# A change to a kernel

A Trainium2 kernel in raw Bass for eight cores. Each change is traced through the code before it is run; then its result is given, and at the end why.

## The inputs

From the reference program:

~~~python
kernel_name = 'mk_seq_preln_d1_jaxref_1024_10f608'
def setup_inputs(seed: int = 0):
    np.random.seed(seed)
    _w = jnp.asarray
    def _L0_attn_setup():
        import jax, jax.numpy as jnp
        import numpy as np
        DIM = 1024
        HEADS = 16
        DHEAD = 64
        INNER = HEADS * DHEAD
        B, N = (1, 2048)
        ROPE_BASE = 10000.0
        LN_EPS = 1e-05
        def rope_tables(seq_len, d, dtype):
            theta = 1.0 / ROPE_BASE ** (jnp.arange(0, d, 2, dtype=dtype) / d)
            pos = jnp.arange(seq_len, dtype=dtype)
            freqs = pos[:, None] * theta[None, :]
            emb = jnp.concatenate([freqs, freqs], axis=-1)
            return (jnp.cos(emb), jnp.sin(emb))
        def apply_rotary(x, cos, sin):
            x1, x2 = (x[..., ::2], x[..., 1::2])
            x_rot = jnp.stack([-x2, x1], axis=-1).reshape(x.shape)
            return x * cos + x_rot * sin
        key = jax.random.key(seed)
        ks = jax.random.split(key, 6)
        x = jax.random.normal(ks[0], (B, N, DIM), dtype=jnp.float32)
        gamma = jnp.ones((DIM,), dtype=jnp.float32)
        Wq = jax.random.normal(ks[1], (DIM, INNER), dtype=jnp.float32) * 0.02
        Wkv = jax.random.normal(ks[2], (DIM, 2 * INNER), dtype=jnp.float32) * 0.02
        W_bilinear = jnp.eye(DHEAD, dtype=jnp.float32)[None] + jax.random.normal(ks[3], (HEADS, DHEAD, DHEAD), dtype=jnp.float32) * 0.02
        Wo = jax.random.normal(ks[4], (INNER, DIM), dtype=jnp.float32) * 0.02
        return {'x': x, 'gamma': gamma, 'Wq': Wq, 'Wkv': Wkv, 'W_bilinear': W_bilinear, 'Wo': Wo}
    _L0_attn_in = _L0_attn_setup()
    def _L0_ffn_setup():
        import jax, jax.numpy as jnp
        import numpy as np
        B, S, D, H, E, K = (4, 1024, 1024, 2048, 8, 2)
        key = jax.random.key(seed)
        ks = jax.random.split(key, 5)
        s = 0.02
        return {'x': jax.random.normal(ks[0], (B, S, D), jnp.float32), 'W1': jax.random.normal(ks[1], (E, H, D), jnp.float32) * s, 'b1': jnp.zeros((E, H), jnp.float32), 'W2': jax.random.normal(ks[2], (E, D, H), jnp.float32) * s, 'b2': jnp.zeros((E, D), jnp.float32), 'Wg': jax.random.normal(ks[3], (E, D), jnp.float32) * s, 'bg': jnp.zeros((E,), jnp.float32)}
    _L0_ffn_in = _L0_ffn_setup()
    _d = {
        "L0_attn_x": _L0_attn_in["x"],
        "L0_attn_gamma": _L0_attn_in["gamma"],
        "L0_attn_Wq": _L0_attn_in["Wq"],
        "L0_attn_Wkv": _L0_attn_in["Wkv"],
        "L0_attn_W_bilinear": _L0_attn_in["W_bilinear"],
        "L0_attn_Wo": _L0_attn_in["Wo"],
        "L0_ffn_W1": _L0_ffn_in["W1"],
        "L0_ffn_b1": _L0_ffn_in["b1"],
        "L0_ffn_W2": _L0_ffn_in["W2"],
        "L0_ffn_b2": _L0_ffn_in["b2"],
        "L0_ffn_Wg": _L0_ffn_in["Wg"],
        "L0_ffn_bg": _L0_ffn_in["bg"],
    }
    _x0 = _d["L0_attn_x"]
    _d["L0_attn_x"] = jax.random.normal(jax.random.fold_in(jax.random.key(seed), 1), (4, 4096, 1024), dtype=_x0.dtype)
    del _x0
    return _d
~~~

## The kernel

This version passes the check below. Parts that the changes do not touch are left out, as marked.

~~~python
import itertools
import numpy as np
import ml_dtypes
from contextlib import ExitStack
import concourse.bass as bass
import concourse.mybir as mybir
from concourse.bass_utils import run_bass_kernel_spmd
F32 = mybir.dt.float32
BF16 = mybir.dt.bfloat16
U32 = mybir.dt.uint32
AF = mybir.ActivationFunctionType
ALU = mybir.AluOpType
AX = mybir.AxisListType
SEQ = 4096
OWN = 2048
D = 1024
# ... lines 17 to 29 left out
VT = 384
SBUF_BYTES = 207 * 1024
class Arena:
    def __init__(self, nc, st):
        self.words = SBUF_BYTES // 4
        self.t = st.enter_context(nc.sbuf_tensor("arena", [128, self.words], F32))
        self.off = 0
        self.marks = []
    def _alloc(self, bytes_pp):
        off = (self.off + 63) // 64 * 64
        assert off + bytes_pp <= SBUF_BYTES, f"arena overflow: {off}+{bytes_pp}"
        self.off = off + bytes_pp
        return off
    def f32(self, cols, rows=128):
        off = self._alloc(cols * 4)
        return self.t[0:rows, off // 4: off // 4 + cols]
    def bf16(self, cols, rows=128):
        off = self._alloc(cols * 2 + (cols * 2) % 4)
        nw = (cols * 2 + 3) // 4
        return self.t[0:rows, off // 4: off // 4 + nw].bitcast(BF16)[:, 0:cols]
    def u32(self, cols):
        return self.f32(cols).bitcast(U32)
    def mark(self):
        self.marks.append(self.off)
    def reset(self):
        self.off = self.marks.pop()
# ... lines 56 to 62 left out
def build_nc():
# ... lines 64 to 67 left out
    wq = dt("wq", [D, D], F32, kind="ExternalInput").ap()
# ... lines 69 to 91 left out
    with ExitStack() as st:
        S = Sems(nc, st)
        A = Arena(nc, st)
        PB = st.enter_context(nc.psum_tensor("PB", [128, 4096], F32))
        pb = [PB[:, i * 512:(i + 1) * 512] for i in range(8)]
        pbT = PB[:, 3584:4096].bitcast(BF16)
        pbU = [PB[:, 3072:3584].bitcast(BF16), pbT]
        pbV = [PB[:, 0:512].bitcast(BF16), PB[:, 512:1024].bitcast(BF16)]
        c_ident = A.bf16(128)
        c_rot = A.bf16(128)
        c_ones128b = A.bf16(128)
        c_onesrow = A.f32(128, rows=1)
        c_wbt = A.bf16(H * DH)
        c_b1 = A.f32(NEXP * (HID // 128))
        c_wg = A.bf16(8 * NEXP)
        c_bg = A.f32(NEXP, rows=1)
        c_identf = A.f32(128)
        c_iota = A.f32(40)
        c_tok = A.u32(16)
        c_tri = A.bf16(128)
        c_gamma = A.f32(8)
        c_eps = A.f32(1)
        c_eps2 = A.f32(1)
# ... lines 115 to 123 stand in the diff
        a_sin = A.bf16(SEQ)
        a_wk = A.bf16(D)
        a_wq = A.bf16(D)
        a_wv = A.bf16(2 * D)
        a_raw = [A.bf16(512) for _ in range(3)]
        a_t1 = [A.bf16(512) for _ in range(3)]
        a_t2 = A.bf16(512)
        a_qr = [A.bf16(512) for _ in range(2)]
# ... lines 132 to 137 stand in the diff
        a_kT = [A.bf16(SEQ) for _ in range(2)]
        a_qT = [A.bf16(OWN) for _ in range(2)]
        v_off = A.off
        a_v = [A.bf16(32 * VT) for _ in range(2)]
        v_end = A.off
        A.off = max(A.off, base + 133 * 1024)
        a_xnT = A.bf16(8 * SEQ).rearrange("p (d t) -> p d t", t=SEQ)
        ao_off = base + 148 * 1024
        assert A.off <= SBUF_BYTES, A.off
        A.off = ao_off
        a_aoT = A.bf16(8 * OWN)
        A.off = p_off
        n_xn = [A.bf16(D) for _ in range(4)]
        n_x = [A.f32(D)]
        assert A.off <= p_off + NP * 2048
        A.off = v_off + 32 * VT * 2
        n_x += [A.f32(D) for _ in range(5)]
        assert A.off <= v_end
        def ones_of(g):
            return a_v[g].rearrange("p (b f) -> p b f", f=192)[:, :, 64:128]
        def values_of(g, i):
            return a_v[g][:, 2 * i * VT:(2 * i + 2) * VT].rearrange(
                "p (b k f) -> p b k f", k=3, f=64)[:, :, 0:3:2, :]
        def units_of(q):
            if q == 0:
                for c in range(8):
                    yield "k", c
                    if c < 4:
# ... lines 166 to 207 stand in the diff
            for kind, i in units_of(q):
                unit_no[q, kind, i] = len(unit_no)
                if kind in "kq":
                    raw_of[len(raw_no)] = (q, kind, i)
# ... lines 212 to 222 stand in the diff
            u = unit_no[q, kind, i]
            bank = pb[6 + u % 2]
            if piece == 0 and u >= 2:
                e.wait_ge(S["fe"], u - 1)
            if kind in "kq":
                w = a_wk if kind == "k" else a_wq
                if piece == 0 and i == 0:
# ... lines 230 to 246 stand in the diff
                                 start=(d == 0), stop=(d == 7))
            elif kind in "rs":
                src = (q, "k" if kind == "r" else "q", i)
                e.wait_ge(S["fe"], unit_no[src] + 1)
                r = e.matmul(bank, c_rot, a_raw[raw_no[src] % 3], start=True, stop=True)
            elif kind == "b":
                e.wait_ge(S["qr"], 4 * q + i + 1)
                e.wait_ge(S["wbs"], 1)
                for hp in range(2):
                    r = e.matmul(bank[hp * 64:hp * 64 + 64, :],
                                 c_wbt[hp * 64:hp * 64 + 64,
                                       (2 * q + hp) * 64:(2 * q + hp + 1) * 64],
                                 a_qr[i % 2][hp * 64:hp * 64 + 64, :], start=True, stop=True)
            elif kind == "n":
                if i < 2:
                    e.wait_ge(S["sqk"], 8 * q + 4 * i + 4)
                else:
                    e.wait_ge(S["sqq"], 4 * q + 4)
                for c in range(4):
                    r = e.matmul(bank[32 * c:32 * c + 32, :], c_ones128b[:, 0:32],
                                 (a_sqq if i == 2 else a_sqk)[c], start=True, stop=True)
            elif kind == "t":
                e.wait_ge(S["km"], q + 1)
                e.transpose(bank[0:1, 0:128], s_nm[:, 3:4], c_identf)
                r = e.transpose(bank[0:1, 128:256], s_nm[:, 2:3], c_identf)
            else:
                e.wait_ge(S["bch"], 10 * q + 10)
                r = e.matmul(bank[:, 0:1], c_onesrow, s_bv[0:1, 10:11], start=True, stop=True)
            if last:
# ... lines 276 to 282 stand in the diff
            g = group_of(q)
            if q % 2 and q < 7 or q == 0:
                e.wait_ge(S["wv"], 16 * (g + 1))
                w3 = a_wv.rearrange("p (d f) -> p d f", d=8)
                e.tensor_tensor(out=w3, in0=w3,
                                in1=c_gamma.unsqueeze(2).broadcast_to((128, 8, 256)),
                                op=ALU.mult).then_inc(S["wvs"], 1)
        def unit_dve(e, q, kind, i):
            u = unit_no[q, kind, i]
            bank = pb[6 + u % 2]
            e.wait_ge(S["fu"], u + 1)
            toks = slice(i * 512, (i + 1) * 512)
            if kind in "kq":
                n = raw_no[q, kind, i]
                if n >= 3:
                    pq, pk, pi = raw_of[n - 3]
                    e.wait_ge(S["fu"], unit_no[pq, "r" if pk == "k" else "s", pi] + 1)
                e.tensor_copy(a_raw[n % 3], bank).then_inc(S["fe"], 1)
                e.wait_ge(S["fe"], u + 1)
                if n == 0:
                    e.wait_ge(S["tcos"], 16)
                e.tensor_tensor(out=a_t1[n % 3], in0=a_raw[n % 3], in1=a_cos[:, toks],
                                op=ALU.mult).then_inc(S["t1"], 1)
            elif kind in "rs":
# ... lines 307 to 309 left out
                e.tensor_tensor(out=a_t2, in0=bank, in1=a_sin[:, toks],
                                op=ALU.mult).then_inc(S["fe"], 1)
                e.wait_ge(S["fe"], u + 1)
                e.wait_ge(S["t1"], n + 1)
                if kind == "r":
# ... lines 315 to 319 left out
                    if i >= 4:
                        e.wait_ge(S["fu"], unit_no[q, "n", 0] + 1)
                    elif q:
                        e.wait_ge(S["fu"], unit_no[q - 1, "n", 1] + 1)
                    e.tensor_tensor(out=a_sqk[i % 4], in0=a_kT[q % 2][:, toks],
                                    in1=a_kT[q % 2][:, toks], op=ALU.mult).then_inc(S["sqk"], 1)
                else:
                    if 4 * q + i >= 2:
                        pq, pi = (4 * q + i - 2) // 4, (4 * q + i - 2) % 4
                        e.wait_ge(S["fu"], unit_no[pq, "b", pi] + 1)
                    e.tensor_tensor(out=a_qr[i % 2], in0=a_t1[n % 3], in1=a_t2,
                                    op=ALU.add).then_inc(S["qr"], 1)
            elif kind == "v":
                g = group_of(q)
                if g >= 2 and i in (0, 8):
                    e.wait_ge(S["av"], 128 * (2 * g - 2))
                if g == 1 and i == 0:
                    e.wait_ge(S["ap"], 32)
                    e.memset(ones_of(1), 1.0)
                e.tensor_copy(values_of(g % 2, i), bank.rearrange(
                    "p (b k f) -> p b k f", k=2, f=64)).then_inc(S["fe"], 1)
            elif kind == "b":
                if q >= 2 and i == 0:
                    e.wait_ge(S["sim"], 128 * (q - 1))
                e.tensor_copy(a_qT[q % 2][:, toks], bank).then_inc(S["fe"], 1)
                e.wait_ge(S["fe"], u + 1)
                if q:
                    e.wait_ge(S["fu"], unit_no[q - 1, "n", 2] + 1)
                e.tensor_tensor(out=a_sqq[i], in0=a_qT[q % 2][:, toks], in1=a_qT[q % 2][:, toks],
                                op=ALU.mult).then_inc(S["sqq"], 1)
            elif kind == "n":
                if q:
                    e.wait_ge(S["fu"], unit_no[q - 1, "t", 0] + 1)
                e.tensor_reduce(s_nm[:, i:i + 1], bank, axis=AX.X, op=ALU.max).then_inc(S["fe"], 1)
                if i == last_n[q]:
                    e.wait_ge(S["fe"], u + 1)
                    e.tensor_tensor(out=s_nm[:, 3:4], in0=s_nm[:, 0:1], in1=s_nm[:, 1:2],
                                    op=ALU.max).then_inc(S["km"], 1)
            elif kind == "t":
                shift_dve(e, q, u, bank)
            else:
                e.tensor_copy(s_bias[:, q:q + 1], bank[:, 0:1]).then_inc(S["fe"], 1)
        def shift_dve(e, q, u, bank):
            def v(k):
                return s_bv[0:1, k:k + 1]
            e.tensor_reduce(s_bv[0:1, 0:2], bank[0:1, 0:256].rearrange("p (k t) -> p k t", k=2),
                            axis=AX.X, op=ALU.max).then_inc(S["fe"], 1)
            e.wait_ge(S["fe"], u + 1)
            e.tensor_tensor(out=v(2), in0=v(0), in1=v(1), op=ALU.mult).then_inc(S["bch"], 1)
# ... lines 369 to 373 left out
                            scalar2=None, op0=ALU.add).then_inc(S["bch"], 1)
            for k in range(2):
                y, done = v(4 + 3 * k), 10 * q + 3 + 3 * k
                e.wait_ge(S["bch"], done)
                e.reciprocal(v(5 + 3 * k), y).then_inc(S["bch"], 1)
                e.wait_ge(S["bch"], done + 1)
                e.scalar_tensor_tensor(out=v(6 + 3 * k), in0=v(5 + 3 * k), scalar=v(2), in1=y,
                                       op0=ALU.mult, op1=ALU.add).then_inc(S["bch"], 1)
                e.wait_ge(S["bch"], done + 2)
                e.tensor_scalar(out=v(7 + 3 * k), in0=v(6 + 3 * k),
                                scalar1=0.5 if k == 0 else -0.5,
                                scalar2=0.0 if k == 0 else SHIFT, op0=ALU.mult,
                                op1=ALU.add).then_inc(S["bch"], 1)
            e.wait_ge(S["bch"], 10 * q + 9)
            e.tensor_copy(v(11), v(10)).then_inc(S["bch"], 1)
# ... lines 389 to 420 stand in the diff
                         in_=PB[:, (t % 4) * 512:(t % 4 + 1) * 512].bitcast(BF16).rearrange(
                             "p (d c) -> p d c", d=8), func=AF.Copy).then_inc(S["xt"], 1)
        def lift_pe(e, t):
            e.wait_ge(S["ap"], t + 1)
            if t >= 4:
                e.wait_ge(S["xt"], t - 3)
            for d in range(8):
                r = e.transpose(
# ... lines 429 to 471 stand in the diff
        def begin_act(e):
# ... lines 473 to 487 stand in the diff
                    e.wait_ge(S["ap"], t - NX + 1)
                e.dma_start(out=n_x[t % NX], in_=x_roll[t * 128:(t + 1) * 128, :]).then_inc(
                    S[f"x{t % NX}"], 16)
        def const_act(e):
            e.dma_start(out=c_ident, in_=identb[:]).then_inc(S["c_ident"], 16)
            e.dma_start(out=c_rot, in_=rotmat[:]).then_inc(S["cs"], 16)
            e.dma_start(out=c_gamma, in_=gamma[:]).then_inc(S["cs"], 16)
            e.dma_start(out=c_ones128b, in_=ones128b[:]).then_inc(S["cs"], 16)
            e.dma_start(out=c_onesrow, in_=onesrow_f[:]).then_inc(S["cs"], 16)
            e.dma_start(out=c_identf, in_=identf[:]).then_inc(S["cs"], 16)
            e.dma_start(out=c_bg, in_=bg[:]).then_inc(S["cs"], 16)
            e.dma_start(out=c_b1, in_=b1c[:]).then_inc(S["cs"], 16)
            e.dma_start(out=c_iota, in_=iotas[:]).then_inc(S["cs"], 16)
            e.dma_start(out=c_tok, in_=toks[:]).then_inc(S["cs"], 16)
            e.dma_start(out=c_tri, in_=trib[:]).then_inc(S["cs"], 16)
            e.dma_start(out=a_cos, in_=costab[:]).then_inc(S["tcos"], 16)
            e.dma_start(out=a_sin, in_=sintab[:]).then_inc(S["tsin"], 16)
# ... lines 505 to 526 stand in the diff
        def scores_pe(e, n):
            p, qc, js = n // 128, n // 32 % 4, n % 32
            if n >= 2:
                e.wait_ge(S["exp"], n - 1)
            if n % 128 == 0:
                e.wait_ge(S["fe"], unit_no[p, "b", 3] + 1)
                e.wait_ge(S["kt"], 8 * p + 8)
            for hp in range(2):
                r = e.matmul(pb[(n % 2) * 2 + hp],
                             a_kT[p % 2][hp * 64:(hp + 1) * 64, js * 128:(js + 1) * 128],
                             a_qT[p % 2][hp * 64:(hp + 1) * 64, qc * 512:(qc + 1) * 512],
                             start=True, stop=True)
            r.then_inc(S["sim"], 1)
# ... lines 540 to 549 stand in the diff
                v0 = js * VT + p % 2 * 192 + hp * 64
                r = e.matmul(pb[4 + hp], a_v[p // 2 % 2][:, v0:v0 + 128],
                             a_p[n % NP][:, hp * 512:(hp + 1) * 512],
                             start=(js == 0), stop=(js == 31))
            r.then_inc(S["av"], 1)
        def values_at(s):
            for c in (s // 32 - 1, s // 32):
                for j in range(32):
                    if c >= 0 and c < 32 and c * 32 + late(j) == s:
                        yield c * 32 + j
        def attn_pe(e):
            for p in range(NPAIR):
                fill = pieces_of(p + 1) if p < 7 else iter(())
                for off in range(128):
                    n = p * 128 + off
# ... lines 565 to 572 stand in the diff
                    values_pe(e, k)
        def attn_act(e):
            e.preload_act_table(AF.Exp)
            for n in range(1024):
                p = n // 128
                if n % 128 == 0:
                    e.wait_ge(S["fe"], unit_no[p, "z", 0] + 1)
                e.wait_ge(S["sim"], n + 1)
                if n >= NP:
# ... lines 582 to 592 stand in the diff
                    e.wait_ge(S["fu"], unit_no[7, "z", 0] + 1)
            else:
# ... lines 595 to 605 stand in the diff
                    weights_dve(e, p + 1)
# ... lines 607 to 625 stand in the diff
            e.wait_ge(S["ao0"], 16 * 14)
            e.wait_ge(S["ao1"], 16 * 14)
            for p in range(7):
                e.dma_start(out=a_aoT[:, p * OWN:(p + 1) * OWN], in_=aod[p]).then_inc(
                    S["aol"], 16)
        def warm_burst(e, n=24):
            for _ in range(n):
                e.matmul(pb[7][0:1, :], c_ones128b[0:1, 0:1], c_wbt[0:1, 0:512],
                         start=True, stop=True)
        with nc.Block("attn") as blk:
            def sp(e):
                begin_sp(e)
                attn_sp(e)
            def pool(e):
                e.dma_start(out=c_wbt, in_=wbt2[:]).then_inc(S["wbt"], 16)
                weights_pool(e, 0)
# ... lines 642 to 660 left out
        assert A.off == base
# ... lines 662 to 665 left out
        b_off = A.off
        f_w1[1] = A.bf16(8 * HID)
        f_w2[1] = A.bf16(16 * D)
        c_off = A.off
# ... lines 670 to 674 left out
        f_y = [A.f32(D) for _ in range(NY)]
        f_b2 = [A.f32(D) for _ in range(2)]
        f_tok = [A.u32(NJ) for _ in range(2)]
        f_wsel = [A.f32(NJ) for _ in range(2)]
# ... lines 679 to 692 left out
        f_du = [A.u32(16) for _ in range(2)]
        f_cnt = A.f32(2)
        f_flag = A.u32(1)
        f_st = [A.f32(12) for _ in range(2)]
        f_mv = [A.f32(2) for _ in range(2)]
        f_sd = [A.f32(2) for _ in range(2)]
        end_off = A.off
        A.off = b_off
# ... lines 701 to 704 left out
        f_tT = [A.bf16(D) for _ in range(2)]
        assert A.off <= c_off
        A.off = c_off
        r_x = [A.f32(D) for _ in range(4)]
        assert A.off <= ao_off and end_off - 4096 >= ao_off + 2 * 8 * OWN or True
        A.off = b_off + 33280
        g_lnT = A.bf16(8 * OWN)
        g_res = [A.f32(D) for _ in range(16)]
        assert A.off <= SBUF_BYTES, A.off
# ... lines 714 to 716 left out
        A.off = max(A.off, end_off)
        g_comb = A.f32(128)
        g_comb2 = A.f32(128)
        assert A.off <= SBUF_BYTES, A.off
        tok4 = f_ix.rearrange("p (m e) -> p m e", e=8)
        mx3 = f_mx.rearrange("p (m e) -> p m e", e=8)
        def oproj_pe(e, m):
            for oh in range(2):
# ... lines 725 to 727 left out
                for c in range(8):
                    r = e.matmul(pb[n % 4],
# ... lines 730 to 741 left out
        def gate_pe(e, m):
# ... lines 743 to 745 left out
            for d in range(8):
                e.matmul(pb[4][:, m * 8:(m + 1) * 8], f_tT[m % 2][:, d * 128:(d + 1) * 128],
                         c_wg[:, d * 8:(d + 1) * 8], start=(d == 0), stop=False)
            e.matmul(pb[4][:, m * 8:(m + 1) * 8], c_onesrow, c_bg, start=False,
                     stop=True).then_inc(S["gate"], 1)
        def place_pe(e, g):
# ... lines 752 to 754 left out
            po = pb[5][:, g * 32:(g + 1) * 32]
# ... lines 756 to 760 left out
            for t in range(3):
                m = 4 * g + t
                r = e.matmul(pb[5][:, (m + 1) * 8:(g + 1) * 32].rearrange(
# ... lines 764 to 766 left out
            if g == 3:
                for m in range(16):
                    r = e.matmul(pb[5][:, 128:136], c_ones128b, f_ms[:, m * 8:(m + 1) * 8],
# ... lines 770 to 785 left out
        def res_dve(e, m):
            e.wait_ge(S[f"rx{m % 4}"], 16 * (m // 4 + 1))
            for oh in range(2):
                n = m * 2 + oh
                e.wait_ge(S["omm"], n + 1)
                e.tensor_tensor(out=r_x[m % 4][:, oh * 512:(oh + 1) * 512],
                                in0=r_x[m % 4][:, oh * 512:(oh + 1) * 512],
                                in1=pb[n % 4], op=ALU.add).then_inc(S["oev"], 1)
            for oh in range(2):
                e.wait_ge(S["oev"], m * 2 + oh + 1)
                e.bn_stats(f_st[m % 2][:, oh * 6:oh * 6 + 6],
# ... lines 797 to 800 left out
            e.bn_aggr(f_mv[m % 2], f_st[m % 2]).then_inc(S["lag"], 1)
        def apply_dve(e, m):
            e.wait_ge(S["lsq"], m + 1)
            e.reciprocal(f_sd[m % 2][:, 1:2], f_sd[m % 2][:, 0:1]).then_inc(S["lrc"], 1)
            e.wait_ge(S["lrc"], m + 1)
            e.tensor_scalar(out=f_xr[:, m, 0:D], in0=r_x[m % 4], scalar1=f_mv[m % 2][:, 0:1],
                            scalar2=f_sd[m % 2][:, 1:2], op0=ALU.subtract,
                            op1=ALU.mult).then_inc(S["lap"], 1)
        def top_dve(e, m):
            sl = slice(m * 8, (m + 1) * 8)
            e.wait_ge(S["gate"], m + 1)
            e.tensor_copy(f_lg[:, sl], pb[4][:, sl]).then_inc(S["glg"], 1)
# ... lines 813 to 820 left out
        def choose_dve(e, g):
            m0, c0 = 4 * g, 32 * g
            csl = slice(c0, c0 + 32)
# ... lines 824 to 837 left out
        def weigh_dve(e, g):
            m0 = 4 * g
            w1c, w2c = slice(m0, m0 + 4), slice(16 + m0, 20 + m0)
# ... lines 841 to 844 left out
            e.reciprocal(f_w[:, w1c], f_ex[:, m0:m0 + 4]).then_inc(S["gw"], 1)
            e.wait_ge(S["gw"], 4 * g + 2)
            e.tensor_tensor(out=f_w[:, w2c], in0=f_w[:, w1c], in1=f_dl[:, m0:m0 + 4],
                            op=ALU.mult).then_inc(S["gw"], 1)
# ... lines 849 to 853 left out
        def place_dve(e, g):
            m0, csl = 4 * g, slice(32 * g, 32 * g + 32)
            e.wait_ge(S["gpl"], g + 1)
            e.tensor_tensor(out=f_p2, in0=pb[5][:, csl], in1=c_iota[:, 8:40],
                            op=ALU.add).then_inc(S["gps"], 1)
            e.wait_ge(S["gps"], g + 1)
            for k, mk in enumerate((f_m1, f_m2)):
                n = g * 2 + k
                e.tensor_tensor(out=f_pr, in0=f_p2, in1=mk[:, csl], op=ALU.mult).then_inc(
# ... lines 863 to 869 left out
        def count_dve(e):
            e.wait_ge(S["gpl"], 4)
            e.tensor_reduce(f_cnt[:, 0:1], pb[5][:, 128:136], axis=AX.X, op=ALU.max).then_inc(
# ... lines 873 to 895 left out
        def pre_act(e):
            for s in range(16 + 8):
                if s == 0 or (s >= 8 and s % 4 == 0 and s < 16):
                    e.preload_act_table(AF.Sqrt)
                if s < 16:
# ... lines 901 to 903 left out
                    e.activation(out=f_sd[s % 2][:, 0:1], in_=f_mv[s % 2][:, 1:2], func=AF.Sqrt,
                                 bias=c_eps).then_inc(S["lsq"], 1)
                if 2 <= s < 18:
# ... lines 907 to 910 left out
                    e.activation(out=f_tT[m % 2], in_=pbU[m % 2], func=AF.Copy).then_inc(
# ... lines 912 to 929 left out
        def pre_pool(e):
# ... lines 931 to 933 left out
            e.wait_ge(S["fill"], 16 * NEXP)
# ... lines 935 to 1002 left out
        def turn_slots_act(e, ex, j):
# ... lines 1004 to 1007 left out
            e.activation(out=f_xT.rearrange("p (d c) -> p d c", d=8)[
                :, :, j * 128:(j + 1) * 128],
                in_=pbV[k % 2].rearrange("p (d c) -> p d c", d=8),
                func=AF.Copy).then_inc(S["xev"], 1)
        def slots_act(e):
            for j in range(NJ):
                turn_slots_act(e, 0, j)
            for ex in range(NEXP):
                for g in range(2):
                    for hf in range(16):
# ... lines 1018 to 1021 left out
                        e.activation(out=f_hT[:, hf * CAP + g * HC:hf * CAP + (g + 1) * HC],
                                     in_=pb[n % 4][:, 0:HC], func=AF.Relu,
                                     bias=c_b1[:, ex * 16 + hf:ex * 16 + hf + 1]).then_inc(
# ... lines 1025 to 1027 left out
        def slots_pe(e):
            for j in range(NJ):
                turn_slots_pe(e, 0, j)
            for ex in range(NEXP):
# ... lines 1032 to 1034 left out
                for g in range(2):
                    for hf in range(16):
# ... lines 1037 to 1039 left out
                        for d in range(8):
                            r = e.matmul(
                                pb[n % 4][:, 0:HC],
# ... lines 1043 to 1047 left out
                for j in range(NJ):
                    e.wait_ge(S["h"], ex * 32 + (16 if (j + 1) * 128 <= HC else 32))
                    for oh in range(2):
# ... lines 1051 to 1053 left out
                        for hf in range(16):
                            r = e.matmul(
                                pb[4 + k % 4],
# ... lines 1057 to 1060 left out
                    if ex + 1 < NEXP:
# ... lines 1062 to 1064 left out
                        elif j in (2, 3):
                            turn_slots_pe(e, ex + 1, 2 * j - 3)
                            turn_slots_pe(e, ex + 1, 2 * j - 2)
        def slots_dve(e):
            for ex in range(NEXP):
# ... lines 1070 to 1074 left out
                e.scalar_tensor_tensor(out=f_wtmp, in0=f_rowt[:, :, 1], scalar=float(ex),
                                       in1=f_rowt[:, :, 2], op0=ALU.is_equal,
                                       op1=ALU.mult).then_inc(S["wt"], 1)
# ... lines 1078 to 1081 left out
                for j in range(NJ):
# ... lines 1083 to 1085 left out
                    for oh in range(2):
                        k = t * 2 + oh
                        e.wait_ge(S["ymm"], k + 1)
                        e.tensor_tensor(out=f_y[t % NY][:, oh * 512:(oh + 1) * 512],
                                        in0=f_b2[ex % 2][:, oh * 512:(oh + 1) * 512],
                                        in1=pb[4 + k % 4], op=ALU.add).then_inc(S["ya"], 1)
                    e.wait_ge(S["wsel"], ex + 1)
                    e.wait_ge(S["ya"], 2 * t + 2)
                    e.tensor_scalar(out=f_y[t % NY], in0=f_y[t % NY],
                                    scalar1=f_wsel[ex % 2][:, j:j + 1], scalar2=None,
                                    op0=ALU.mult).then_inc(S["yb"], 1)
# ... lines 1097 to 1120 left out
        def dense_act(e):
            for ex in range(NEXP):
                for tc in range(4):
                    for hf in range(16):
# ... lines 1125 to 1128 left out
                        e.activation(out=g_hT[:, hf * 512:(hf + 1) * 512], in_=pb[hf % 4],
                                     func=AF.Relu,
                                     bias=c_b1[:, ex * 16 + hf:ex * 16 + hf + 1]).then_inc(
                                         S["dh"], 1)
        def dense_pe(e):
# ... lines 1134 to 1141 left out
            for ex in range(NEXP):
# ... lines 1143 to 1146 left out
                for tc in range(4):
                    for hf in range(16):
# ... lines 1149 to 1151 left out
                        elif n == 0:
                            e.wait_ge(S["dlev"], 16)
                        for d in range(8):
                            r = e.matmul(
                                pb[hf % 4],
# ... lines 1157 to 1163 left out
                    elif tc == 0:
                        e.wait_ge(S["wa2"], 16)
                    for m4 in range(4):
                        m = tc * 4 + m4
                        for oh in range(2):
# ... lines 1169 to 1172 left out
                            for hf in range(16):
                                r = e.matmul(
                                    pb[b],
# ... lines 1176 to 1179 left out
        def dense_dve(e):
# ... lines 1181 to 1183 left out
            e.tensor_tensor(out=by_tile(g_comb), in0=by_tile(f_m1), in1=w1b, op=ALU.mult)
            e.tensor_tensor(out=by_tile(g_comb2), in0=by_tile(f_m2), in1=w2b,
                            op=ALU.mult).then_inc(S["dc"], 1)
# ... lines 1187 to 1196 left out
            for ex in range(NEXP):
                for m in range(16):
                    for oh in range(2):
# ... lines 1200 to 1207 left out
                        e.tensor_tensor(out=g_t[:, oh * 512:(oh + 1) * 512],
                                        in0=g_b2[ex % 2][:, oh * 512:(oh + 1) * 512],
                                        in1=pb[4 + (m * 2 + oh) % 4],
                                        op=ALU.add).then_inc(S["dyb"], 1)
                        e.wait_ge(S["dyb"], k + 1)
                        e.scalar_tensor_tensor(
# ... lines 1214 to 1217 left out
                            op0=ALU.mult, op1=ALU.add).then_inc(S["dyev"], 1)
# ... lines 1219 to 1263 left out
def _host_constants():
# ... lines 1265 to 1276 left out
    return dict(costab=bf(cosfm), sintab=bf(sinfm), identb=bf(identb),
                rotmat=bf(rot), ones128b=bf(np.ones((128, 128), np.float32)),
                onesrow_f=np.ones((1, 128), np.float32),
# ... lines 1280 to 1285 left out
                trib=bf(np.triu(np.ones((128, 128), np.float32), 1)))
# ... lines 1287 to 1291 left out
def make_in_maps(L0_attn_x, L0_attn_gamma, L0_attn_Wq, L0_attn_Wkv, L0_attn_W_bilinear,
                 L0_attn_Wo, L0_ffn_W1, L0_ffn_b1, L0_ffn_W2, L0_ffn_b2, L0_ffn_Wg,
                 L0_ffn_bg):
    C = np.ascontiguousarray
    x = np.asarray(L0_attn_x, dtype=np.float32)
    consts = _host_constants()
    A = np.asarray(L0_attn_W_bilinear, np.float32).transpose(0, 2, 1)
    wb_half = C(A.transpose(1, 0, 2).reshape(64, H * DH))
    wbt2 = np.concatenate([wb_half, wb_half], axis=0)
    shared = dict(
        gamma=C(np.asarray(L0_attn_gamma, np.float32).reshape(8, 128).T),
        wq=C(np.asarray(L0_attn_Wq, np.float32)),
# ... lines 1304 to 1322 left out
    for core in range(8):
# ... lines 1324 to 1328 left out
        own_sl = slice(o * OWN, (o + 1) * OWN)
        oth_sl = slice((1 - o) * OWN, (2 - o) * OWN)
# ... lines 1331 to 1344 left out
    for core in range(8):
# ... lines 1346 to 1348 left out
~~~

## The check

Each version is built for the chip and then run in the instruction-level simulator with its race detector on. The run must end, and the outputs must be finite and agree with the reference within bounds. A version can fail by a data race, a semaphore race, a deadlock, NaN or inf, wrong values, a read of memory that it has not written, or a refusal by the build. The simulator fills memory that was never written with NaN and refuses most reads of bytes that still belong to an earlier tile.

## Change 1, to the kernel above

~~~diff
--- before.py
+++ after.py
@@ -115,9 +115,9 @@
         s_bias = A.f32(NPAIR)
         s_nm = A.f32(4)
         s_bv = A.f32(16, rows=1)
-        n_st = [A.f32(12) for _ in range(2)]
-        n_mv = [A.f32(2) for _ in range(2)]
-        n_rs = [A.f32(3) for _ in range(2)]
+        n_st = [A.f32(12) for _ in range(4)]
+        n_mv = [A.f32(2) for _ in range(4)]
+        n_rs = [A.f32(3) for _ in range(4)]
         A.mark()
         base = A.off
         a_cos = A.bf16(SEQ)
@@ -132,6 +132,7 @@
         a_sqk = [A.bf16(512) for _ in range(4)]
         a_sqq = [A.bf16(512) for _ in range(4)]
         a_rec = A.f32(512)
+        a_av = A.f32(512)
         a_ao = [A.bf16(512) for _ in range(2)]
         p_off = A.off
         a_p = [A.bf16(1024) for _ in range(NP)]
@@ -166,42 +167,38 @@
                         yield "q", c
                     if c == 4:
                         yield "n", 0
-                    yield "v", 2 * c
                     yield "r", c
                     if c < 4:
                         yield "s", c
-                    yield "v", 2 * c + 1
-                    if c < 4:
                         yield "b", c
                     if c == 5:
                         yield "n", 2
                 yield "n", 1
-            else:
-                v0 = 0 if q % 2 else 8
-                for c in range(8):
-                    yield "k", c
-                    if c:
-                        yield "r", c - 1
-                    if q < 7:
-                        yield "v", v0 + c
-                    if c == 4:
-                        yield "n", 0
-                yield "q", 0
-                yield "r", 7
-                yield "q", 1
-                yield "s", 0
-                yield "n", 1
-                yield "q", 2
-                yield "s", 1
-                yield "b", 0
-                yield "q", 3
-                yield "s", 2
-                yield "b", 1
-                yield "s", 3
-                yield "b", 2
-                yield "b", 3
-                yield "n", 2
+                yield "t", 0
+                yield "z", 0
+                return
+            v0 = 0 if q % 2 else 8
+            v = [("v", v0 + c) for c in range(8 if q < 7 else 0)]
+            yield from (("q", 0), ("q", 1), ("s", 0), ("q", 2), ("s", 1), ("b", 0), ("q", 3),
+                        ("s", 2), ("b", 1), ("k", 0), ("s", 3), ("b", 2))
+            for c in range(1, 8):
+                yield "k", c
+                yield "r", c - 1
+                if c == 1:
+                    yield "b", 3
+                if c == 2:
+                    yield "n", 2
+                if c == 4:
+                    yield "n", 0
+                if c % 2:
+                    yield from v[c // 2:c // 2 + 1]
+            yield from v[4:5]
+            yield "r", 7
+            yield from v[5:6]
+            yield "n", 1
+            yield from v[6:7]
             yield "t", 0
+            yield from v[7:8]
             yield "z", 0
         unit_no, raw_no, raw_of, last_n = {}, {}, {}, {}
         for q in range(NPAIR):
@@ -212,11 +209,19 @@
                     raw_no[q, kind, i] = len(raw_no)
                 if kind == "n":
                     last_n[q] = i
+        def pieces_in(kind):
+            return 8 if kind in "kqv" else 1
         def pieces_of(q):
             for kind, i in units_of(q):
-                n = 4 if kind in "kqv" else 1
-                for piece in range(n):
-                    yield kind, i, piece, piece == n - 1
+                for piece in range(pieces_in(kind)):
+                    yield kind, i, piece, piece == pieces_in(kind) - 1
+        def piece_count(q):
+            return sum(1 for _ in pieces_of(q))
+        def pieces_due(q, off):
+            if off < FIRST:
+                return 0
+            n, span = piece_count(q), 128 - FIRST
+            return (off - FIRST + 1) * n // span - (off - FIRST) * n // span
         def group_of(q):
             return (q + 1) // 2
         def piece_pe(e, q, kind, i, piece, last):
@@ -230,17 +235,15 @@
                     e.wait_ge(S["wsc"], 2 * q + 2)
                 if piece == 0 and q == 0:
                     e.wait_ge(S["xt"], 4 * i + 4)
-                for d in (2 * piece, 2 * piece + 1):
-                    r = e.matmul(bank, w[:, d * 128:(d + 1) * 128],
-                                 a_xnT[:, d, i * 512:(i + 1) * 512], start=(d == 0), stop=(d == 7))
+                r = e.matmul(bank, w[:, piece * 128:(piece + 1) * 128],
+                             a_xnT[:, piece, i * 512:(i + 1) * 512],
+                             start=(piece == 0), stop=(piece == 7))
             elif kind == "v":
                 g = group_of(q)
-                tile, half = 2 * i + piece // 2, piece % 2
+                tile = 2 * i + piece // 4
                 if piece == 0 and i in (0, 8):
                     e.wait_ge(S["wvs"], g + 1)
-                if piece == 0 and q == 0:
-                    e.wait_ge(S["xt"], 2 * i + 2)
-                for d in range(4 * half, 4 * half + 4):
+                for d in (piece % 4 * 2, piece % 4 * 2 + 1):
                     r = e.matmul(bank[:, (tile % 2) * 256:(tile % 2 + 1) * 256],
                                  a_xnT[:, d, tile * 128:(tile + 1) * 128],
                                  a_wv[:, d * 256:(d + 1) * 256],
@@ -276,7 +279,7 @@
                 r.then_inc(S["fu"], 1)
         def weights_dve(e, q):
             gam = c_gamma.unsqueeze(2).broadcast_to((128, 8, 128))
-            for k, (w, name) in enumerate(((a_wk, "wk"), (a_wq, "wq"))):
+            for k, (w, name) in enumerate(((a_wq, "wq"), (a_wk, "wk"))):
                 e.wait_ge(S[name], 16 * (q + 1))
                 w3 = w.rearrange("p (d f) -> p d f", d=8)
                 e.tensor_tensor(out=w3, in0=w3, in1=gam, op=ALU.mult).then_inc(S["wsc"], 1)
@@ -389,32 +392,32 @@
         NX = 6
         def norm_dve(e, t):
             e.wait_ge(S[f"x{t % NX}"], 16 * (t // NX + 1))
-            e.bn_stats(n_st[t % 2][:, 0:6], n_x[t % NX][:, 0:512])
-            e.bn_stats(n_st[t % 2][:, 6:12], n_x[t % NX][:, 512:1024]).then_inc(S["nst"], 1)
+            e.bn_stats(n_st[t % 4][:, 0:6], n_x[t % NX][:, 0:512])
+            e.bn_stats(n_st[t % 4][:, 6:12], n_x[t % NX][:, 512:1024]).then_inc(S["nst"], 1)
             e.wait_ge(S["nst"], t + 1)
-            e.bn_aggr(n_mv[t % 2], n_st[t % 2]).then_inc(S["nag"], 1)
+            e.bn_aggr(n_mv[t % 4], n_st[t % 4]).then_inc(S["nag"], 1)
         def scale_dve(e, t):
-            rs = n_rs[t % 2]
+            rs = n_rs[t % 4]
             e.wait_ge(S["nsq"], t + 1)
-            if t >= 2:
-                e.wait_ge(S["ap"], t - 1)
+            if t >= 4:
+                e.wait_ge(S["ap"], t - 3)
             e.reciprocal(rs[:, 1:2], rs[:, 0:1]).then_inc(S["nrc"], 1)
             e.wait_ge(S["nrc"], t + 1)
-            e.scalar_tensor_tensor(out=rs[:, 2:3], in0=n_mv[t % 2][:, 0:1], scalar=-1.0,
+            e.scalar_tensor_tensor(out=rs[:, 2:3], in0=n_mv[t % 4][:, 0:1], scalar=-1.0,
                                    in1=rs[:, 1:2], op0=ALU.mult, op1=ALU.mult).then_inc(
                                        S["nnb"], 1)
         def root_act(e, t):
             e.wait_ge(S["nag"], t + 1)
-            if t >= 2:
-                e.wait_ge(S["nrc"], t - 1)
-            e.activation(out=n_rs[t % 2][:, 0:1], in_=n_mv[t % 2][:, 1:2], func=AF.Sqrt,
+            if t >= 4:
+                e.wait_ge(S["nrc"], t - 3)
+            e.activation(out=n_rs[t % 4][:, 0:1], in_=n_mv[t % 4][:, 1:2], func=AF.Sqrt,
                          scale=1.0 + EPS, bias=c_eps2).then_inc(S["nsq"], 1)
         def apply_act(e, t):
             e.wait_ge(S["nnb"], t + 1)
             if t >= 4:
                 e.wait_ge(S["nlt"], t - 3)
             e.activation(out=n_xn[t % 4], in_=n_x[t % NX], func=AF.Identity,
-                         scale=n_rs[t % 2][:, 1:2], bias=n_rs[t % 2][:, 2:3]).then_inc(S["ap"], 1)
+                         scale=n_rs[t % 4][:, 1:2], bias=n_rs[t % 4][:, 2:3]).then_inc(S["ap"], 1)
         def keep_act(e, t):
             e.wait_ge(S["nlt"], t + 1)
             e.activation(out=a_xnT[:, :, t * 128:(t + 1) * 128],
@@ -429,43 +432,78 @@
                     PB[:, (t % 4) * 512:(t % 4 + 1) * 512].bitcast(BF16)[:, d * 128:(d + 1) * 128],
                     n_xn[t % 4][:, d * 128:(d + 1) * 128], c_ident)
             r.then_inc(S["nlt"], 1)
-        def chunk_of(c):
-            n = 0
-            for kind, i in units_of(0):
-                if kind == "k":
-                    n = i
-                if n == c and kind not in "tz" and (kind, i) != ("n", 1):
-                    yield kind, i
+        def first_values_pe(e, j):
+            if j == 0:
+                e.wait_ge(S["wvs"], 1)
+            e.wait_ge(S["xt"], 2 * j + 2)
+            if j >= 2:
+                e.wait_ge(S["v0e"], j - 1)
+            for tile in (2 * j, 2 * j + 1):
+                for d in range(8):
+                    r = e.matmul(pb[4 + j % 2][:, (tile % 2) * 256:(tile % 2 + 1) * 256],
+                                 a_xnT[:, d, tile * 128:(tile + 1) * 128],
+                                 a_wv[:, d * 256:(d + 1) * 256], start=(d == 0), stop=(d == 7))
+            r.then_inc(S["v0"], 1)
+        def first_values_act(e, j):
+            e.wait_ge(S["v0"], j + 1)
+            if j == 0:
+                e.wait_ge(S["ones"], 1)
+            e.activation(out=values_of(0, j), in_=pb[4 + j % 2].rearrange(
+                "p (b k f) -> p b k f", k=2, f=64), func=AF.Copy).then_inc(S["v0e"], 1)
+        def units_after(t):
+            c, k = (t - 6) // 4, (t - 6) % 4
+            if c < 0 or c > 7:
+                return
+            if k == 0:
+                yield "k", c
+                if c < 4:
+                    yield "q", c
+                if c == 4:
+                    yield "n", 0
+            if k == 1:
+                yield "r", c
+            if k == 2 and c < 4:
+                yield "s", c
+            if k == 3 and c < 4:
+                yield "b", c
+            if k == 3 and c == 5:
+                yield "n", 2
+        def values_after(t):
+            c, k = (t - 6) // 4, (t - 6) % 4
+            if 0 <= c < 8 and k % 2:
+                yield 2 * c + k // 2
+        LAST = 38
         def begin_pe(e):
             e.wait_ge(S["c_ident"], 16)
-            for c in range(9):
-                for t in range(4 * c, 4 * c + 4 if c < 8 else 0):
-                    lift_pe(e, t)
-                for kind, i in chunk_of(c - 1) if c else ():
-                    if (c, kind) == (1, "k"):
-                        e.wait_ge(S["cs"], 16 * NCS)
-                    for piece in range(4 if kind in "kqv" else 1):
-                        piece_pe(e, 0, kind, i, piece, piece == 3 or kind not in "kqv")
+            for t in range(LAST):
+                if 1 <= t < 33:
+                    lift_pe(e, t - 1)
+                if t == 6:
+                    e.wait_ge(S["cs"], 16 * NCS)
+                for kind, i in units_after(t):
+                    for piece in range(pieces_in(kind)):
+                        piece_pe(e, 0, kind, i, piece, piece == pieces_in(kind) - 1)
+                for j in values_after(t):
+                    first_values_pe(e, j)
             for kind, i in (("n", 1), ("t", 0), ("z", 0)):
                 piece_pe(e, 0, kind, i, 0, True)
         def begin_dve(e):
             e.memset(c_eps, EPS)
             e.memset(c_eps2, EPS * EPS).then_inc(S["eps"], 1)
-            e.memset(ones_of(0), 1.0).then_inc(S["ones"], 1)
-            for c in range(9):
-                for t in range(4 * c, 4 * c + 4 if c < 8 else 0):
+            for t in range(LAST):
+                if t < 32:
                     norm_dve(e, t)
-                    if t % 4:
-                        scale_dve(e, t - 1)
-                if c == 0:
+                if 1 <= t < 33:
+                    scale_dve(e, t - 1)
+                if t == 2:
+                    e.memset(ones_of(0), 1.0).then_inc(S["ones"], 1)
+                if t == 5:
                     e.wait_ge(S["cs"], 16 * NCS)
                     weights_dve(e, 0)
                     e.wait_ge(S["wbt"], 16)
                     e.tensor_scalar(out=c_wbt, in0=c_wbt, scalar1=0.125, scalar2=None,
                                     op0=ALU.mult).then_inc(S["wbs"], 1)
-                if c < 8:
-                    scale_dve(e, 4 * c + 3)
-                for kind, i in chunk_of(c - 1) if c else ():
+                for kind, i in units_after(t):
                     unit_dve(e, 0, kind, i)
             for kind, i in (("n", 1), ("t", 0), ("z", 0)):
                 unit_dve(e, 0, kind, i)
@@ -473,15 +511,15 @@
             const_act(e)
             e.preload_act_table(AF.Sqrt)
             e.wait_ge(S["eps"], 1)
-            for s in range(34):
-                if 1 <= s < 33:
-                    apply_act(e, s - 1)
-                if s >= 2:
-                    keep_act(e, s - 2)
-                if s < 32:
-                    root_act(e, s)
-            e.wait_ge(S["cs"], 16 * NCS)
-            e.wait_ge(S["wbt"], 16)
+            for t in range(LAST + 1):
+                if t < 32:
+                    root_act(e, t)
+                if 1 <= t < 33:
+                    apply_act(e, t - 1)
+                if 2 <= t < 34:
+                    keep_act(e, t - 2)
+                for j in values_after(t - 1):
+                    first_values_act(e, j)
         def begin_sp(e):
             for t in range(32):
                 if t >= NX:
@@ -505,22 +543,24 @@
         NCS = 10
         def weights_pool(e, q):
             if q:
+                e.wait_ge(S["fu"], unit_no[q - 1, "q", 3] + 1)
+            e.dma_start(out=a_wq.rearrange("p (d f) -> p d f", d=8),
+                        in_=wq[:, q * 128:(q + 1) * 128].rearrange(
+                            "(d p) f -> p d f", p=128)).then_inc(S["wq"], 16)
+            if q:
                 e.wait_ge(S["fu"], unit_no[q - 1, "k", 7] + 1)
             e.dma_start(out=a_wk.rearrange("p (d f) -> p d f", d=8),
                         in_=wkv[:, q * 128:(q + 1) * 128].rearrange(
                             "(d p) f -> p d f", p=128)).then_inc(S["wk"], 16)
             g = group_of(q)
             if q % 2 and q < 7 or q == 0:
-                if g:
+                if g >= 2:
                     e.wait_ge(S["fu"], unit_no[2 * g - 2, "v", 15] + 1)
+                elif g == 1:
+                    e.wait_ge(S["v0"], 16)
                 e.dma_start(out=a_wv.rearrange("p (d f) -> p d f", d=8),
                             in_=wkv[:, D + g * 256:D + (g + 1) * 256].rearrange(
                                 "(d p) f -> p d f", p=128)).then_inc(S["wv"], 16)
-            if q:
-                e.wait_ge(S["fu"], unit_no[q - 1, "q", 3] + 1)
-            e.dma_start(out=a_wq.rearrange("p (d f) -> p d f", d=8),
-                        in_=wq[:, q * 128:(q + 1) * 128].rearrange(
-                            "(d p) f -> p d f", p=128)).then_inc(S["wq"], 16)
         FIRST = 6
         def late(j):
             return 5 + j * 28 // 31
@@ -540,10 +580,10 @@
         def values_pe(e, n):
             p, js = n // 128, n % 32
             e.wait_ge(S["exp"], n + 1)
-            if n % 128 == 0:
-                g = p // 2
-                e.wait_ge(S["fe"], unit_no[2 * g, "v", 15] + 1)
-                e.wait_ge(S["ones"], 1)
+            if n == 0:
+                e.wait_ge(S["v0e"], 16)
+            elif n % 256 == 0:
+                e.wait_ge(S["fe"], unit_no[p, "v", 15] + 1)
             for hp in range(2):
                 if js == 0 and n:
                     e.wait_ge(S["aev"], 2 * (n // 32 - 1) + hp + 1)
@@ -565,8 +605,8 @@
                     scores_pe(e, n)
                     for k in values_at(n):
                         values_pe(e, k)
-                    if off >= FIRST:
-                        for piece in itertools.islice(fill, 1):
+                    if p < 7:
+                        for piece in itertools.islice(fill, pieces_due(p + 1, off)):
                             piece_pe(e, p + 1, *piece)
             for n in (1024, 1025):
                 for k in values_at(n):
@@ -582,11 +622,22 @@
                     e.wait_ge(S["av"], n - NP + 1)
                 e.activation(out=a_p[n % NP], in_=PB[:, (n % 2) * 1024:(n % 2 + 1) * 1024],
                              func=AF.Exp, bias=s_bias[:, p:p + 1]).then_inc(S["exp"], 1)
-        def divide_dve(e, c):
+        def divide_dve(e, c, k):
             p, qc = c // 4, c % 4
-            e.wait_ge(S["av"], 32 * (c + 1))
-            e.reciprocal(a_rec[0:64, :], pb[4][64:128, :])
-            e.reciprocal(a_rec[64:128, :], pb[5][0:64, :]).then_inc(S["rec"], 1)
+            if k == 0:
+                e.wait_ge(S["av"], 32 * (c + 1))
+                if c:
+                    e.wait_ge(S["quo"], c)
+                e.tensor_copy(a_rec[0:64, :], pb[4][64:128, :])
+                e.tensor_copy(a_av[0:64, :], pb[4][0:64, :]).then_inc(S["aev"], 1)
+                e.tensor_copy(a_rec[64:128, :], pb[5][0:64, :])
+                e.tensor_copy(a_av[64:128, :], pb[5][64:128, :]).then_inc(S["aev"], 1)
+                return
+            part = slice((k - 1) * 128, k * 128)
+            e.wait_ge(S["aev"], 2 * c + 2)
+            e.reciprocal(a_rec[:, part], a_rec[:, part]).then_inc(S["rec"], 1)
+            if k < 4:
+                return
             if p == 7:
                 dst = a_aoT[:, 7 * OWN + qc * 512:7 * OWN + (qc + 1) * 512]
                 if qc == 0:
@@ -595,11 +646,8 @@
                 dst = a_ao[c % 2]
                 if c >= 2:
                     e.wait_ge(S[f"ao{c % 2}"], 16 * (c // 2))
-            e.wait_ge(S["rec"], c + 1)
-            for hp in range(2):
-                hs = slice(hp * 64, hp * 64 + 64)
-                e.tensor_tensor(out=dst[hs, :], in0=a_rec[hs, :], in1=pb[4 + hp][hs, :],
-                                op=ALU.mult).then_inc(S["aev"], 1)
+            e.wait_ge(S["rec"], 4 * c + 4)
+            e.tensor_tensor(out=dst, in0=a_av, in1=a_rec, op=ALU.mult).then_inc(S["quo"], 1)
         def attn_dve(e):
             for p in range(NPAIR):
                 if p < 7:
@@ -607,19 +655,21 @@
                 fill = pieces_of(p + 1) if p < 7 else iter(())
                 for off in range(128):
                     n = p * 128 + off
-                    if n > 32 and n % 32 == 1:
-                        divide_dve(e, n // 32 - 1)
-                    if off >= FIRST:
-                        for kind, i, piece, last in itertools.islice(fill, 1):
+                    if n > 32 and n % 32 in (1, 2, 3, 4, 5):
+                        divide_dve(e, n // 32 - 1, n % 32 - 1)
+                    if p < 7:
+                        for kind, i, piece, last in itertools.islice(
+                                fill, pieces_due(p + 1, off)):
                             if last:
                                 unit_dve(e, p + 1, kind, i)
-            divide_dve(e, 31)
+            for k in range(5):
+                divide_dve(e, 31, k)
         def attn_sp(e):
             for ex in range(NEXP):
                 e.dma_start(out=xbuf[ex * OWN:ex * OWN + CAP, :],
                             in_=blank[:]).then_inc(S["fill"], 16)
             for c in range(28):
-                e.wait_ge(S["aev"], 2 * c + 2)
+                e.wait_ge(S["quo"], c + 1)
                 e.dma_start(out=aod[c // 4][:, c % 4 * 512:(c % 4 + 1) * 512],
                             in_=a_ao[c % 2]).then_inc(S[f"ao{c % 2}"], 16)
             e.wait_ge(S["fu"], unit_no[7, "z", 0] + 1)
~~~

### Trace

1. Hunks in order.
 - `n_st`, `n_mv`, `n_rs` go from 2 to 4 slots.
 - New SBUF tile `a_av`, 2048 bytes per partition.
 - `units_of` is reordered; pair 0 loses its "v" units.
 - `pieces_in`, `piece_count` and `pieces_due` are new; k, q and v have 8 pieces.
 - `piece_pe` issues one matmul per k/q piece and two per v piece.
 - `weights_dve` scales wq before wk.
 - Norm functions use `t % 4`.
 - `first_values_pe`/`first_values_act` use banks 4 and 5 and semaphores `v0`, `v0e`.
 - The begin loops run on `t`, with ACT's `cs` and `wbt` waits removed.
 - `weights_pool` is reordered, with `v0` guarding `a_wv`.
 - `values_pe` waits change.
 - `divide_dve` splits into five parts with `quo`; `attn_sp` waits on `quo`.

2. Space. From `base`: tables and weights 24576, raw/t1/t2/qr 9216, squares 8192, rec 2048, av 2048, ao 2048, kT and qT 24576, values 49152: 121856 + NP*2048. The setting of NP is left out. The `n_xn`/`n_x` assert needs NP >= 6. With NP = 8 the sum is 138240, past 133*1024 = 136192, so `a_xnT` moves up 2048 and ends at base + 203776. The printed constants put base near 6208, giving 209984 against 211968. That fits, and so do NP = 6 and 7. `n_xn` and `n_x[0]` need 12288 bytes, which is 6*2048. The later `end_off` total is left out; it grows by only 384 bytes.

3. Do `units_after` and `units_of(0)` agree, as `fe` and `fu` are counted by unit? t=6: k0, q0; t=7: r0; t=8: s0; t=9: b0. At c=4: k4, n0, then r4. At c=5: k5, r5, n2 at t=29. Last, r7 at t=35; then n1, t, z. `units_of(0)` gives k, q, n0, r, s, b, n2 in the same order, 31 units. The numbering matches on PE and DVE.

4. Norm slots. `root_act(t)` writes rs[0:1] after `nrc >= t-3`, so the reciprocal of t-4 has read it. `scale_dve(t)` writes rs[1:3] after `ap >= t-3`, so apply t-4 is done. `bn_aggr(t)` overwrites `n_mv[t%4]`; DVE already met `nsq >= t-3` in scale t-4, which covers ACT's read. `n_x` reload waits `ap >= t-5`. All four closed.

5. Can the begin loops deadlock? PE at t lifts t-1 and needs `ap >= t`, from ACT's iteration t. That needs `nnb >= t`, from scale t-1, which DVE runs before its units at t. Scale t-1 needs `nsq >= t`, ACT iteration t-1. PE's k_c at t=4c+6 needs `xt >= 4c+4`, which is keep 4c+3 in ACT iteration 4c+5, needing lift 4c+3 from PE iteration 4c+4. First-value j=2c at t=4c+7 and its copy by ACT at t+1: ACT waits only on an earlier PE iteration. The last, j=15 at t=37, is copied at ACT t=38, inside `range(LAST + 1)`. No cycle.

6. Banks 4 and 5 in the prologue. j=2 waits `v0e >= 1`, so copy 0 is out; j=15 waits 14, so copy 13 is out. The attention's first write waits `v0e >= 16`. Lifts use banks 0 to 3 and units 6 and 7. Output and input shapes are both [128, 4, 2, 64]; ScalarE may read PSUM, and Copy appears in every table set per the Trainium skill's page "ScalarE: Activation LUTs". ACT's j=0 copy waits `ones`, so the removed `ones` wait in `values_pe` is covered through `v0e`.

7. Who still needs ACT's removed `cs` and `wbt` waits? In attention ACT reads `s_bias` after `fe` for z, which follows DVE's own waits for both at t=5. PE waits `cs` at t=6. Later reads of `c_b1` come in later code, after that chain.

8. Reordered units, q >= 1: q0 q1 s0 q2 s1 b0 q3 s2 b1 k0 s3 b2 k1 r0 b3 v k2 r1 n2 ... k4 r3 n0 k5 r4 v ... k7 r6 v v r7 v n1 v t v z. A fourth raw, q3, reuses slot 0 and needs s0, earlier. k0 needs s1, k1 needs s2, k2 needs s3, k3 needs r0: each earlier. `a_qr`: s2 needs b0, s3 needs b1, both earlier. `a_sqk`: r4 needs n0, earlier; n0 needs four `sqk`, given by r3. n2 needs b3. n1 is last, matching `last_n`, and t follows. No wait points forward.

9. `pieces_due`: q=1 has 32+64+64+21 = 181 pieces over 122 steps. off=6 gives 1, off=7 gives 1, and the sum telescopes to 181 at off=127. q=7 has 117. PE and DVE slice alike. Could z at off 127 block the next pair? It needs `bch` from t, eight v pieces earlier; exp 128 waits its `fe`, while PE can issue scores 128 and 129 freely. It resolves.

10. Weights. `wsc >= 2q+2` covers both scalings, so their order is harmless. Pool reloads wq after q3, wk after k7, and wv for q=1 after `v0 >= 16`, when all first-value matmuls are done. For q=3 it waits `unit_no[2, "v", 15]`, which exists. `values_pe` at n=256, 512, 768 looks up v15 of pairs 2, 4, 6, all present. DVE's group-2 copies into `a_v[0]` wait `av >= 256`, reached at off 1 of pair 2.

11. Divide. At n=33, k=0 waits `av >= 32`; the copies read bank 4 twice, then `aev` 1, bank 5 twice, then `aev` 2. Value matmul 32 at step 37 waits 1 for hp 0 and 2 for hp 1, so neither bank is overwritten during a read. n=34 to 37 do 128 columns each after `aev >= 2`; the product waits `rec >= 4`. Next c=1 waits `quo >= 1` before overwriting `a_rec` and `a_av`. Chunk 30 runs at n=993 to 997, and chunk 31 after the loop, `rec >= 128`. Rows pair denominators and values as before: a_rec[0:64] from pb[4][64:128], a_av[0:64] from pb[4][0:64]. Both SBUF inputs start at partition 0, so VectorE's differing-quadrant hazard does not arise.

12. `attn_sp` waits `quo >= c+1` before the store, and DVE reuses `a_ao[c % 2]` after `ao`. `Sems` is left out; whether it makes names on demand cannot be read, though f-string keys point to it.

13. Weighing: no fault followed from a printed line. The riskiest new access is the ScalarE/TensorE exchange on banks 4 and 5 handed to the attention, closed by `e.wait_ge(S["v0e"], 16)`. Next is in-place reuse of `a_rec`, closed by `e.wait_ge(S["quo"], c)`. The residual risk is the unseen space total and hidden lines. The forecast is a pass.

Verdict before the run: it passes the check (chance of passing: 86 in 100).

### Result

The version passed the check. It also gave the right result on a Trainium2 chip.

## Why change 1 passed

A near version failed with a data race:

~~~text
RaceCondition: Single-core race (core 0)
WRITE(arena) without proper synchronization with prior op READ(arena) which is DVE instruction #1125, but this WRITE is only synchronized with DVE instructions through #1124.
Prior Instruction I-15316 : DVE TensorTensor out=[dt.bfloat16@arena_set+26656:[[105984, 128], [1, 512]]] in=[dt.float32@arena_set+12560:[[52992, 128], [1, 512]], dt.float32@arena_set+12048:[[52992, 128], [1, 512]]] op=AluOpType.mult  update:S[s_quo]++1
Current Instruction I-15318 : DVE TensorCopy out=[dt.float32@arena_set+12048:[[52992, 64], [1, 512]]] in=[dt.float32@PB_set+264192:[[4096, 64], [1, 512]]] 
~~~

From that version to this one:

~~~diff
--- before.py
+++ after.py
@@ -627,4 +627,6 @@
             if k == 0:
                 e.wait_ge(S["av"], 32 * (c + 1))
+                if c:
+                    e.wait_ge(S["quo"], c)
                 e.tensor_copy(a_rec[0:64, :], pb[4][64:128, :])
                 e.tensor_copy(a_av[0:64, :], pb[4][0:64, :]).then_inc(S["aev"], 1)
~~~

The easiest break is reuse of `a_rec` and `a_av` by the next chunk. `divide_dve` part 4 reads both in the product that increments `quo`; part 0 of the next chunk overwrites both. The line that keeps this right is `e.wait_ge(S["quo"], c)`: chunk c starts copying only after c products have completed.

The near version differs only by lacking that wait. Its message names the pair. I-15316 is the `mult` with `update:S[s_quo]++1`, reading floats at 12560 (`a_av`) and 12048 (`a_rec`). I-15318 is the copy from `pb[4][64:128, :]` into 12048. Both run on DVE, yet the write is synchronized only through #1124, while the read is #1125. The deciding rule comes from the message: program order between two DVE instructions does not count as order here. The Trainium skill's VectorE page measures stale same-engine read-after-write; harm to a chip from the near version is not run.

The copied values also release PSUM safely: `aev` rises after both reads of each bank, before the value matmuls of the next chunk. In the old kernel `a_av` did not exist, and `aev` came from the final product itself, the last read of `a_rec`.

The trace in hindsight. The forecast was right. Step 11 decided it: "Next c=1 waits `quo >= 1` before overwriting `a_rec` and `a_av`", the very line the near version lacked. Step 3 is false in "in the same order, 31 units": the kinds it lists there, k, q, n0, r, s, b and n2, make 30 units, and pair 0 has 33 with n1, t and z. Step 2 rested on the left-out `NP` and on an estimated base; the message's 12048 gives 48192 bytes for `a_rec`, hence `a_cos`, the first tile behind `base`, at 6208, which confirms the estimate. The pass settles the doubts about space and about `Sems` accepting the new names.

To carry over. When a change splits a computation into parts that stage data in a single SBUF buffer, check that the next round's first write is ordered after the last read by a wait or an explicit drain, even when both instructions run on VectorE.
